# A change to a kernel

A Trainium2 kernel in raw Bass. Each change is traced through the code before it is run; then its result is given, and at the end why.

## The inputs

From the reference program:

~~~python
kernel_name = 'mk_gnn_ffn_d1_gnn_r32_990c88'
~~~

The reference program's inputs, by name, type and shape:

~~~text
x: float32 [3125, 256]
src: int32 [50000]
dst: int32 [50000]
L0_gnn_Wq: float32 [256, 256]
L0_gnn_bq: float32 [256]
L0_gnn_Wk: float32 [256, 256]
L0_gnn_bk: float32 [256]
L0_gnn_Wv: float32 [256, 256]
L0_gnn_bv: float32 [256]
L0_gnn_Wo: float32 [256, 256]
L0_gnn_bo: float32 [256]
L0_gnn_W1: float32 [256, 512]
L0_gnn_b1: float32 [512]
L0_gnn_W2: float32 [512, 256]
L0_gnn_b2: float32 [256]
L0_gnn_bn1_g: float32 [256]
L0_gnn_bn1_b: float32 [256]
L0_gnn_bn2_g: float32 [256]
L0_gnn_bn2_b: float32 [256]
L0_ffn_router_w1: float32 [256, 128]
L0_ffn_router_b1: float32 [128]
L0_ffn_router_w2: float32 [128, 6]
L0_ffn_router_b2: float32 [6]
L0_ffn_expert_w1: float32 [6, 256, 256]
L0_ffn_expert_b1: float32 [6, 256]
L0_ffn_expert_w2: float32 [6, 256, 256]
L0_ffn_expert_b2: float32 [6, 256]
L0_ffn_expert_w3: float32 [6, 256, 256]
L0_ffn_expert_b3: float32 [6, 256]
~~~

## The kernel

This version passes the check below. Parts that the changes do not touch are left out, as marked.

~~~python
from contextlib import ExitStack
import concourse.bass as bass
from concourse import mybir
F32 = mybir.dt.float32
BF16 = mybir.dt.bfloat16
I32 = mybir.dt.int32
ALU = mybir.AluOpType
ACT = mybir.ActivationFunctionType
X = mybir.AxisListType.X
P = 128
N = 3125
D = 256
DC = D // P
HEADS = 8
HD = D // HEADS
E = 50000
NT = -(-N // P)
NTAIL = N - (NT - 1) * P
ET = -(-E // P)
ETAIL = E - (ET - 1) * P
SB = 16
BATCHES = -(-(ET + NT - 1) // SB)
STEPS = BATCHES * SB
TC = 98
TCH = -(-ET // TC)
TB = 4
ROW = D + HEADS
HOME = ROW + HEADS
AGG = HOME
G = 4
NG = SB // G
PARTS = 3
RING = 3
BANKS = 3
BIG = 1e30
FAR = 65536.0
EPS = 1e-5
NEG_SLOPE = 0.2
NC = 448
NCH = -(-N // NC)
NCT = N - (NCH - 1) * NC
FF = 512
FC = FF // P
NEXP = 6
RH = 128
S = 2 * P
ETILES = (2 * N + NEXP * (S - 1)) // S
SLOTC = ETILES * S // P
EMAX = -(-N // S)
WEXP = 2 * DC * D + 2 * DC
def bcast(ap, shape):
    return ap.to_broadcast(shape)
def in_pairs(eng, n, body, peel=1):
    for j in range(min(2 * peel, n)):
        body(j, j % 2)
    if n // 2 > peel:
        with eng.Fori(peel, n // 2) as i:
            body(i * 2, 0)
            body(i * 2 + 1, 1)
    if n % 2 and n > 2 * peel:
        body(n - 1, 0)
class Alloc:
    def __init__(self, nc, ctx, phase):
        self.nc, self.ctx, self.phase = nc, ctx, phase
    def sb(self, name, shape, dt=F32):
        return self.ctx.enter_context(self.nc.sbuf_tensor(f"{self.phase}_{name}", shape, dt))
    def ps(self, name, shape, dt=F32):
        return self.ctx.enter_context(self.nc.psum_tensor(f"{self.phase}_{name}", shape, dt))
    def sem(self, name):
        return self.ctx.enter_context(self.nc.semaphore(f"{self.phase}_{name}"))
def apart(eng, passed):
    eng.sem_inc(passed, 1)
class Chain:
    def __init__(self, eng, sem):
        self.eng, self.sem, self.n = eng, sem, 0
    def link(self, ins):
        self.mark(ins)
        self.join()
    def mark(self, ins):
        ins.then_inc(self.sem, 1)
        self.n = self.n + 1
    def join(self):
        self.eng.wait_ge(self.sem, self.n)
# ... lines 84 to 107 left out
    def _(sp):
        def store_row(j, k):
            sp.wait_ge(row_ready, j + 1)
            sp.dma_start(io["table"][bass.ds(j * P, P), :], qkv[:, k, 2 * D:]).then_inc(row_out[k], 16)
        in_pairs(sp, NT, store_row)
        sp.wait_ge(row_out[0], 16 * ((NT + 1) // 2))
        sp.wait_ge(row_out[1], 16 * (NT // 2))
    @block.gpsimd
    def _(pool):
        def keep_xnT(j, k):
            pool.wait_ge(xnT_ready, j + 1)
            apart(pool, go)
            nc.gpsimd.tensor_copy(xnT[:, :, bass.ds(j * P, P)],
                                  xnT_ring[:, k, :].rearrange("p (c n) -> p c n", c=DC)).then_inc(xnT_kept, 1)
        in_pairs(pool, NT, keep_xnT)
    @block.scalar
    def _(act):
        def normalize(j, k):
            if not isinstance(j, int) or j >= 2:
                act.wait_ge(xnT_done, j - 1)
                apart(act, act_passed)
            row = bass.ds(j, 1)
            nc.scalar.activation(xn[:, k, :], xN[:, row, :].rearrange("p a d -> p (a d)"), ACT.Identity,
                                 bias=offset[:, row], scale=rstd[:, row]).then_inc(xn_ready, 1)
        def evacuate(j, k):
            act.wait_ge(xnT_done, j + 1)
            if not isinstance(j, int) or j >= 2:
                act.wait_ge(xnT_kept, j - 1)
                act.wait_ge(qkv_done, j - 1)
            nc.scalar.copy(xnT_ring[:, k, :], psT[k][:, 0:D]).then_inc(xnT_ready, 1)
        def keep_s(j, k):
            act.wait_ge(row_ready, j + 1)
            apart(act, act_passed)
            nc.scalar.copy(sTab[:, bass.ds(j, 1), :].rearrange("p a h -> p (a h)"), qkv[:, k, 3 * D:]).then_inc(s_kept, 1)
        def step(j, k):
            evacuate(j, k)
            normalize(j + 2, k)
            keep_s(j - 2, k)
# ... lines 146 to 168 left out
        def heads(j, k):
            c.n = base + 2 * j
            dve.wait_ge(qkv_done, j + 1)
            if not isinstance(j, int) or j >= 2:
                dve.wait_ge(row_out[k], (j - k) * 8)
                dve.wait_ge(s_kept, j - 1)
            c.link(nc.vector.tensor_tensor(qkv[:, k, 0:3 * D], psQKV[k][:, 0:3 * D], bias[:], ALU.add))
            c.link(nc.vector.scalar_tensor_tensor(qk[:, k, :], qkv[:, k, 0:D], float(HD) ** -0.5, qkv[:, k, D:2 * D], ALU.mult, ALU.mult))
            nc.vector.tensor_reduce(qkv[:, k, 3 * D:], qk[:, k, :].rearrange("p (h c) -> p h c", h=HEADS), X, ALU.add).then_inc(row_ready, 1)
# ... lines 178 to 180 left out
        def transpose(j, k):
            pe.wait_ge(xn_ready, j + 1)
            if not isinstance(j, int) or j >= 2:
                pe.wait_ge(xnT_ready, j - 1)
            for c in range(DC):
                last = nc.tensor.transpose(psT[k][:, c * P:(c + 1) * P], xn[:, k, c * P:(c + 1) * P], ident[:])
            last.then_inc(xnT_done, 1)
# ... lines 188 to 197 left out
        def step(j, k):
            if not isinstance(j, int) or j + 1 < NT:
                transpose(j + 1, 1 - k)
            product(j, k)
        in_pairs(pe, NT, step)
def plan_steps(nc, a, io, keep, plan, nodes, home):
# ... lines 204 to 257 left out
    LASTP = ET - 1 - (TCH - 1) * TC
# ... lines 259 to 297 left out
    def _(act):
        act.wait_ge(var_ready, 1)
        nc.scalar.activation(xstd[:], xvar[:], ACT.Sqrt).then_inc(std_ready, 1)
# ... lines 301 to 371 left out
        c.mark(nc.vector.tensor_scalar(plan["through"][:], t1[:], -1.0, BIG, ALU.add, ALU.mult))
# ... lines 373 to 390 left out
def load_dense_weights(nc, sp, sem, io, wts):
    for name, key in (("Wo", "wo"), ("W1", "w1"), ("W2", "w2"), ("router_w1", "rw1")):
        sp.dma_start(wts[key][:], io[name].rearrange("(c p) n -> p c n", p=P)).then_inc(sem, 16)
    sp.dma_start(wts["rw2"][:], io["router_w2"]).then_inc(sem, 16)
# ... lines 395 to 402 left out
def run_steps(nc, a, io, keep, plan, home, wts, vself):
    ident, sTab = keep["ident"], keep["sTab"]
    rows = [a.sb(f"rows{i}", [P, SB, AGG]) for i in range(RING)]
    away = a.sb("away", [P, 2, G, P], BF16)
    hot16 = a.sb("hot16", [P, RING, NG, G, P], BF16)
    hotT = a.sb("hotT", [P, 2, G, P], BF16)
    sParts = a.sb("s_parts", [P, NT + 1, PARTS, HEADS], BF16)
# ... lines 410 to 417 left out
    ends = a.sb("ends", [P, 2, SB])
    ahead = [a.sb(f"ahead{i}", [HEADS, SB + 1]) for i in range(RING)]
    behind = a.sb("behind", [HEADS, SB + 1])
    join = a.sb("join_max", [HEADS, 2, SB])
# ... lines 422 to 431 left out
    change = a.sb("change", [1, HEADS])
    ident16 = a.sb("ident16", [P, P], BF16)
    dst = plan["dst"]
    early = vself[:].rearrange("p j d -> p (j d)")
    dstB = early[:, 0:2 * TB * P].rearrange("p (k b s h) -> p k b s h", k=2, b=TB, h=HEADS)
    dstTs, differs = (early[:, n * 2 * TB * P:(n + 1) * 2 * TB * P].rearrange("p (k b e) -> p k b e", k=2, b=TB) for n in (1, 2))
    psHot = [a.ps(f"psHot{i}", [P, G, P], BF16) for i in range(2)]
    psD = a.ps("psD", [P, SB, PARTS * HEADS])
    psHome = [a.ps(f"psHome{i}", [P, 512]) for i in range(BANKS)]
    psJoin = a.ps("psJoin", [P, 512])
    psS = psJoin[:, 0:P]
    psM = psS.rearrange("p (s h) -> p s h", h=HEADS)
    psEnds = psJoin[0:HEADS, 128:128 + 2 * SB].rearrange("p (q s) -> p q s", q=2)
    psOuter = psJoin[:, 192:192 + 2 * SB].rearrange("p (q s) -> p q s", q=2)
    psWas = psJoin[0:1, 256:256 + HEADS]
    psRatio = psJoin[:, 320:320 + HEADS]
    psExp = a.ps("psExp", [P, SB, HEADS])
    psDT = [psHome[i][:].rearrange("p (b e) -> p b e", e=P) for i in range(2)]
    dstB_ready = a.sem("dstB_ready")
    dT_done = a.sem("dT_done")
    dT_copied = a.sem("dT_copied")
    differs_ready = a.sem("differs_ready")
    edge_ready = a.sem("edge_ready")
    gathered = [[a.sem(f"gathered{i}_{g}") for g in range(NG)] for i in range(RING)]
    weights_in = a.sem("weights_in")
    start = a.sem("start")
    away_ready = a.sem("away_ready")
    home_hot_ready = a.sem("home_hot_ready")
    hot_ready = a.sem("hot_ready")
    hotT_done = a.sem("hotT_done")
    hotT_ready = a.sem("hotT_ready")
    sd_done = a.sem("sd_done")
    sd_ready = a.sem("sd_ready")
    ss_ready = a.sem("ss_ready")
    ssT_done = a.sem("ssT_done")
    ssT_ready = a.sem("ssT_ready")
    ends_ready = a.sem("ends_ready")
    ends_done = a.sem("ends_done")
    join_ready = a.sem("join_ready")
    outer_done = a.sem("outer_done")
    runT_ready = a.sem("runT_ready")
    run_done = a.sem("run_done")
    arg_ready = a.sem("arg_ready")
    exp_ready = a.sem("exp_ready")
    was_ready = a.sem("was_ready")
    ratio_ready = a.sem("ratio_ready")
    change_ready = a.sem("change_ready")
    change_done = a.sem("change_done")
    rescaled = a.sem("rescaled")
    msg_ready = a.sem("msg_ready")
    home_done = a.sem("home_done")
    home_added = a.sem("home_added")
    chain = a.sem("dve_chain")
    act_passed = a.sem("act_passed")
    block = a.ctx.enter_context(nc.Block())
    def past(b, first=1):
        return not isinstance(b, int) or b >= first
    def more(b, n):
        return not isinstance(b, int) or b + n < BATCHES
    def in_rounds(eng, body):
        for b in range(BATCHES):
            body(b, b % RING, b // RING)
    def windows(engine, b, g):
        _, w = nc.values_load_multi_w_load_instructions(
            plan["windowI"][0:1, bass.ds(b * SB + g * G, G)], engines=[engine], min_val=0, max_val=NT,
            skip_runtime_bounds_check_because="a step minus its tile is a window")
        return w
    @block.gpsimd
    def _(pool):
        for b in range(BATCHES):
            for s in range(SB):
                if b >= RING and s % G == 0:
                    pool.wait_ge(home_done, (b - RING) * SB + s + G)
                pool.indirect_dma_start(rows[b % RING][:, s, 0:ROW], None, io["table"],
                                        bass.IndirectOffsetOnAxis(plan["srcI"][:, b * SB + s:b * SB + s + 1], 0)).then_inc(gathered[b % RING][s // G], 16)
    @block.sync
    def _(sp):
        load_dense_weights(nc, sp, weights_in, io, wts)
        sp.wait_ge(start, 3)
        sp.dma_start(vself[:], io["table"].rearrange("(j p) n -> p j n", p=P)[:, :, 0:D]).then_inc(weights_in, 16)
        sp.wait_ge(weights_in, 16 * (15 + 2 * NEXP))
    groups = [range(b, min(b + TB, BATCHES)) for b in range(0, BATCHES, TB)]
    def spread_heads(g):
        k, n = g % 2, len(groups[g])
        cols = dst[:, groups[g][0] * SB:(groups[g][-1] + 1) * SB].rearrange("p (b s) -> p b s", s=SB)
        nc.scalar.copy(dstB[:, k, 0:n, :, :], bcast(cols.unsqueeze(3), [P, n, SB, HEADS])).then_inc(dstB_ready, 1)
    def run_edges(act):
        spread_heads(0)
        spread_heads(1)
        for g, members in enumerate(groups):
            k, n = g % 2, len(members)
            act.wait_ge(dT_done, g + 1)
            if g >= 2:
                act.wait_ge(differs_ready, g - 1)
            nc.scalar.copy(dstTs[:, k, 0:n, :], psDT[k][:, 0:n, :]).then_inc(dT_copied, 1)
            if g + 2 < len(groups):
                spread_heads(g + 2)
            act.wait_ge(differs_ready, g + 1)
            nc.scalar.activation(plan["edgeBack"][:, members[0]:members[-1] + 1, P - 1:0:-1], differs[:, k, 0:n, 0:P - 1],
                                 ACT.Copy, scale=-BIG).then_inc(edge_ready, 1)
    @block.scalar
    def _(act):
        def make_hot(x, k, g):
            if past(x, RING):
                act.wait_ge(hotT_done, x * NG - RING * NG + g + 1)
            apart(act, act_passed)
            for s in range(G):
                last = nc.scalar.activation(away[:, g % 2, s, :], plan["iota"][:], ACT.Abs, bias=plan["negRel"][:, bass.ds(x * SB + g * G + s, 1)])
            last.then_inc(away_ready, 1)
            act.wait_ge(away_ready, x * NG + g + 1)
            nc.scalar.activation(hot16[:, k, g, :, :], away[:, g % 2, :, :], ACT.Relu, bias=1.0, scale=-1.0).then_inc(hot_ready, 1)
        def copy_scores(x, k, r):
            for g in range(NG):
                act.wait_ge(gathered[k][g], r * (16 * G) + 16 * G)
            if past(x):
                act.wait_ge(arg_ready, x)
            nc.scalar.copy(ss[:], rows[k][:, :, D:ROW]).then_inc(ss_ready, 1)
        def copy_scores_T(x):
            act.wait_ge(ssT_done, x + 1)
            nc.scalar.copy(ssT[:], psS).then_inc(ssT_ready, 1)
        def copy_hot(x, g):
            act.wait_ge(hotT_done, x * NG + g + 1)
            if past(x) or g >= 2:
                act.wait_ge(sd_done, x * NG + g - 1)
            nc.scalar.copy(hotT[:, g % 2, :, :], psHot[g % 2][:]).then_inc(hotT_ready, 1)
        def exponent(x, k):
            act.wait_ge(was_ready, x + 1)
            nc.scalar.activation(ratio[:], wasr[:], ACT.Exp).then_inc(ratio_ready, 1)
            act.wait_ge(arg_ready, x + 1)
            nc.scalar.activation(psExp[:], ar[:], ACT.Exp).then_inc(exp_ready, 1)
            nc.scalar.activation(rows[k][:, :, D:ROW], ar[:], ACT.Exp).then_inc(exp_ready, 1)
        def home_hot(b, k, g):
            if past(b) or g >= 2:
                act.wait_ge(home_done, b * SB + g * G - G)
            act.wait_ge(hot_ready, b * NG + g + 1)
            nc.scalar.copy(hotHome[:, g % 2, :, :], hot16[:, k, g, :, :]).then_inc(home_hot_ready, 1)
        def batch(b, k, r):
            x, kx = b + 1, (k + 1) % RING
            home_hot(b, k, 1)
            if more(b, 1):
                copy_hot(x, 0)
                copy_hot(x, 1)
            home_hot(b, k, 2)
            if more(b, 1):
                copy_scores(x, kx, r + (k + 1) // RING)
                copy_scores_T(x)
            if more(b, 2):
                make_hot(b + 2, (k + 2) % RING, 0)
            if more(b, 1):
                copy_hot(x, 2)
                copy_hot(x, 3)
            home_hot(b, k, 3)
            if more(b, 2):
                make_hot(b + 2, (k + 2) % RING, 1)
            if more(b, 1):
                exponent(x, kx)
                home_hot(x, kx, 0)
            if more(b, 2):
                make_hot(b + 2, (k + 2) % RING, 2)
                make_hot(b + 2, (k + 2) % RING, 3)
        run_edges(act)
        for g in range(NG):
            make_hot(0, 0, g)
        for g in range(NG):
            copy_hot(0, g)
        copy_scores(0, 0, 0)
        copy_scores_T(0)
        make_hot(1, 1, 0)
        make_hot(1, 1, 1)
        exponent(0, 0)
        home_hot(0, 0, 0)
        make_hot(1, 1, 2)
        make_hot(1, 1, 3)
        in_rounds(act, batch)
    LINKS = 15
    @block.vector
    def _(dve):
        c = Chain(dve, chain)
        nc.vector.tensor_copy(ident16[:], ident[:]).then_inc(start, 1)
        c.link(nc.vector.tensor_copy(sParts[:, :, 0, :], sTab[:]))
        c.link(nc.vector.tensor_tensor(sRest[:], sTab[:], sParts[:, :, 0, :], ALU.subtract))
        c.link(nc.vector.tensor_copy(sParts[:, :, 1, :], sRest[:]))
        c.link(nc.vector.tensor_tensor(sRest[:], sRest[:], sParts[:, :, 1, :], ALU.subtract))
        nc.vector.tensor_copy(sParts[:, :, 2, :], sRest[:]).then_inc(start, 1)
        c.mark(nc.vector.memset(ahead[RING - 1][:, SB:SB + 1], -BIG))
        c.mark(nc.vector.memset(behind[:, SB:SB + 1], -BIG))
        for g, members in enumerate(groups):
            k, n = g % 2, len(members)
            dve.wait_ge(dT_copied, g + 1)
            if g >= 2:
                dve.wait_ge(edge_ready, g - 1)
                c.join()
            nc.vector.tensor_tensor(differs[:, k, 0:n, 0:P - 1], dstTs[:, k, 0:n, 1:P], dstTs[:, k, 0:n, 0:P - 1], ALU.not_equal).then_inc(differs_ready, 1)
            dve.wait_ge(differs_ready, g + 1)
            c.mark(nc.vector.tensor_scalar(plan["edge"][:, members[0]:members[-1] + 1, 1:P], differs[:, k, 0:n, 0:P - 1], -BIG, None, ALU.mult))
        dve.wait_ge(edge_ready, len(groups))
        c.join()
        apart(dve, start)
        base = c.n
        def add_home(b, k, s, w):
            n = b * SB + s
            dve.wait_ge(home_done, n + 1)
            if s:
                dve.wait_ge(home_added, n)
            else:
                dve.wait_ge(rescaled, b * 2 + 2)
            h = home[:, bass.ds(w, 1), :].rearrange("p a d -> p (a d)")
            nc.vector.tensor_tensor(h, h, psHome[(k * SB + s) % BANKS][:, 0:HOME], ALU.add).then_inc(home_added, 1)
        def local_maxima(x):
            c.n = base + x * LINKS
            dve.wait_ge(ssT_ready, x + 1)
            c.link(nc.vector.tensor_tensor_scan(fwd[:], edges_of(x), ssT[:], -BIG, ALU.add, ALU.max))
            c.link(nc.vector.tensor_tensor_scan(local[:, ::-1], back_of(x), fwd[:, ::-1], -BIG, ALU.add, ALU.max))
            nc.vector.tensor_tensor(ends[:], bcast(plan["ofStep"][:].unsqueeze(1), [P, 2, SB]),
                                    bcast(local[:, ::P - 1].unsqueeze(2), [P, 2, SB]), ALU.mult).then_inc(ends_ready, 1)
        def edges_of(x):
            return plan["edge"][:, bass.ds(x, 1), :].rearrange("p a e -> p (a e)")
        def back_of(x):
            return plan["edgeBack"][:, bass.ds(x, 1), :].rearrange("p a e -> p (a e)")
        def join_steps(x, k):
            c.n = base + x * LINKS + 2
            t = bass.ds(x * SB, SB)
            f = ahead[k]
            dve.wait_ge(ends_done, x + 1)
            c.link(nc.vector.tensor_copy(f[:, 0:1], ahead[(k + RING - 1) % RING][:, SB:SB + 1]))
            c.mark(nc.vector.tensor_tensor_scan(f[:, 1:SB + 1], plan["through"][:, t], psEnds[:, 1, :], f[:, 0:1], ALU.add, ALU.max))
            c.link(nc.vector.tensor_tensor_scan(behind[:, SB - 1::-1], plan["throughBack"][:, bass.ds(x, 1), :].rearrange("h a s -> h (a s)"),
                                                psEnds[:, 0, ::-1], -BIG, ALU.add, ALU.max))
            nc.vector.tensor_tensor(join[:, 0, :], f[:, 0:SB], plan["linked"][:, t], ALU.add).then_inc(join_ready, 1)
            nc.vector.tensor_tensor(join[:, 1, :], behind[:, 1:SB + 1], plan["linked"][:, bass.ds(x * SB + 1, SB)], ALU.add).then_inc(join_ready, 1)
        def run_maxima(x):
            c.n = base + x * LINKS + 5
            dve.wait_ge(outer_done, x + 1)
            c.link(nc.vector.tensor_tensor(picked[:], psOuter, bcast(plan["ofStep"][:].unsqueeze(1), [P, 2, SB]), ALU.mult))
            c.link(nc.vector.tensor_reduce(outer[:], picked[:], X, ALU.add))
            c.link(nc.vector.tensor_tensor_scan(fwd[:], edges_of(x), local[:], outer[:, 0:1], ALU.add, ALU.max))
            if past(x):
                dve.wait_ge(run_done, x)
            nc.vector.tensor_tensor_scan(runT[:, ::-1], back_of(x), fwd[:, ::-1], outer[:, 1:2], ALU.add, ALU.max).then_inc(runT_ready, 1)
        def dst_scores(x):
            dve.wait_ge(sd_done, x * NG + NG)
            nc.vector.tensor_reduce(sd[:], psD[:].rearrange("p s (t h) -> p s h t", t=PARTS), X, ALU.add).then_inc(sd_ready, 1)
        def edge_scores(x):
            c.n = base + x * LINKS + 8
            dve.wait_ge(sd_ready, x + 1)
            dve.wait_ge(ss_ready, x + 1)
            if past(x):
                dve.wait_ge(exp_ready, x * 2)
            c.mark(nc.vector.tensor_tensor(at[:], ss[:], sd[:], ALU.add))
            dve.wait_ge(run_done, x + 1)
            c.mark(nc.vector.tensor_tensor(am[:], psM, sd[:], ALU.add))
            c.mark(nc.vector.tensor_tensor(was[:], psWas, sd[0:1, 0, :], ALU.add))
        def leaky_scores(x, k):
            c.n = base + x * LINKS + 11
            c.join()
            c.mark(nc.vector.scalar_tensor_tensor(al[:], at[:], NEG_SLOPE, at[:], ALU.mult, ALU.max))
            c.mark(nc.vector.scalar_tensor_tensor(am[:], am[:], NEG_SLOPE, am[:], ALU.mult, ALU.max))
            c.mark(nc.vector.scalar_tensor_tensor(wasl[:], was[:], NEG_SLOPE, was[:], ALU.mult, ALU.max))
            last = bcast(plan["isLast"][:, bass.ds(x * SB, SB)].unsqueeze(2), [P, SB, HEADS])
            c.mark(nc.vector.tensor_tensor(rows[k][:, :, ROW:AGG], psM, last, ALU.mult))
        def exponents(x):
            c.n = base + x * LINKS + 15
            c.join()
            if past(x):
                dve.wait_ge(ratio_ready, x)
            nc.vector.tensor_tensor(wasr[:], wasl[:], am[0:1, 0, :], ALU.subtract).then_inc(was_ready, 1)
            nc.vector.tensor_tensor(ar[:], al[:], am[:], ALU.subtract).then_inc(arg_ready, 1)
        def messages(b, k, g):
            if g == 0:
                dve.wait_ge(exp_ready, b * 2 + 1)
            v = rows[k][:, g * G:g * G + G, 0:D].rearrange("p s (h c) -> p s h c", h=HEADS)
            ex = bcast(psExp[:, g * G:g * G + G, :].unsqueeze(3), [P, G, HEADS, HD])
            nc.vector.tensor_tensor(v, v, ex, ALU.mult).then_inc(msg_ready, 1)
        def changes(x):
            dve.wait_ge(ratio_ready, x + 1)
            if past(x):
                dve.wait_ge(change_done, x)
            nc.vector.scalar_tensor_tensor(change[:], ratio[:], -1.0, bcast(plan["link"][0:1, bass.ds(x * SB, 1)], [1, HEADS]),
                                           ALU.add, ALU.mult).then_inc(change_ready, 1)
        def rescale(b, w):
            dve.wait_ge(change_done, b + 1)
            if past(b):
                dve.wait_ge(home_added, b * SB)
            h = home[:, bass.ds(w, 1), :].rearrange("p a d -> p (a d)")
            v = h[:, 0:D].rearrange("p (h c) -> p h c", h=HEADS)
            nc.vector.scalar_tensor_tensor(v, bcast(psRatio.unsqueeze(2), [P, HEADS, HD]), 1.0, v, ALU.add, ALU.mult).then_inc(rescaled, 1)
            nc.vector.scalar_tensor_tensor(h[:, D:ROW], psRatio, 1.0, h[:, D:ROW], ALU.add, ALU.mult).then_inc(rescaled, 1)
        def batch(b, k, r):
            x, kx = b + 1, (k + 1) % RING
            w = windows(mybir.EngineType.DVE, b, 0)
            rescale(b, w[0])
            add_home(b, k, 0, w[0])
            messages(b, k, 1)
            add_home(b, k, 1, w[1])
            add_home(b, k, 2, w[2])
            add_home(b, k, 3, w[3])
            if more(b, 1):
                local_maxima(x)
            w = windows(mybir.EngineType.DVE, b, 1)
            add_home(b, k, 4, w[0])
            messages(b, k, 2)
            add_home(b, k, 5, w[1])
            if more(b, 1):
                join_steps(x, kx)
            add_home(b, k, 6, w[2])
            w2 = windows(mybir.EngineType.DVE, b, 2)
            add_home(b, k, 7, w[3])
            if more(b, 1):
                run_maxima(x)
            add_home(b, k, 8, w2[0])
            messages(b, k, 3)
            add_home(b, k, 9, w2[1])
            if more(b, 1):
                dst_scores(x)
            add_home(b, k, 10, w2[2])
            if more(b, 1):
                edge_scores(x)
            add_home(b, k, 11, w2[3])
            if more(b, 1):
                leaky_scores(x, kx)
            w = windows(mybir.EngineType.DVE, b, 3)
            add_home(b, k, 12, w[0])
            if more(b, 1):
                exponents(x)
            add_home(b, k, 13, w[1])
            if more(b, 1):
                changes(x)
                messages(x, kx, 0)
            add_home(b, k, 14, w[2])
            add_home(b, k, 15, w[3])
        local_maxima(0)
        join_steps(0, 0)
        dst_scores(0)
        run_maxima(0)
        edge_scores(0)
        leaky_scores(0, 0)
        exponents(0)
        assert c.n == base + LINKS
        messages(0, 0, 0)
        changes(0)
        in_rounds(dve, batch)
    @block.tensor
    def _(pe):
        def transpose_scores(x):
            pe.wait_ge(ss_ready, x + 1)
            if past(x):
                pe.wait_ge(arg_ready, x)
            nc.tensor.transpose(psS, ss[:].rearrange("p s h -> p (s h)"), ident[:]).then_inc(ssT_done, 1)
        def transpose_hot(x, k, g):
            pe.wait_ge(hot_ready, x * NG + g + 1)
            if past(x) or g >= 2:
                pe.wait_ge(hotT_ready, x * NG + g - 1)
            for s in range(G):
                last = nc.tensor.transpose(psHot[g % 2][:, s, :], hot16[:, k, g, s, :], ident16[:])
            last.then_inc(hotT_done, 1)
        def look_up(x, g):
            w = windows(mybir.EngineType.PE, x, g)
            pe.wait_ge(hotT_ready, x * NG + g + 1)
            if g == 0 and past(x):
                pe.wait_ge(sd_ready, x)
            for s in range(g * G, g * G + G):
                last = nc.tensor.matmul(psD[:, s, :], hotT[:, g % 2, s % G, :],
                                        sParts[:, bass.ds(w[s % G], 1), :, :].rearrange("p a t h -> p (a t h)"), start=True, stop=True)
            last.then_inc(sd_done, 1)
        def step_ends(x):
            pe.wait_ge(ends_ready, x + 1)
            if past(x):
                pe.wait_ge(rescaled, x * 2)
            nc.tensor.matmul(psEnds, plan["ofHead"][:], ends[:], start=True, stop=True).then_inc(ends_done, 1)
        def step_outer(x):
            pe.wait_ge(join_ready, x * 2 + 2)
            nc.tensor.matmul(psOuter, plan["toHead"][:], join[:], start=True, stop=True)
            nc.tensor.matmul(psWas, join[:, 0, 0:1], ident[0:HEADS, 0:HEADS], start=True, stop=True).then_inc(outer_done, 1)
        def transpose_back(x):
            pe.wait_ge(runT_ready, x + 1)
            nc.tensor.transpose(psS, runT[:], ident[:]).then_inc(run_done, 1)
        def spread_change(x):
            pe.wait_ge(change_ready, x + 1)
            pe.wait_ge(home_hot_ready, x * NG + 1)
            nc.tensor.matmul(psRatio, hotHome[0:1, 0, 0, :], change[:], start=True, stop=True).then_inc(change_done, 1)
        def sum_steps(b, k, first, last):
            if first % G == 0:
                pe.wait_ge(exp_ready, b * 2 + 2)
                pe.wait_ge(msg_ready, b * NG + first // G + 1)
                pe.wait_ge(home_hot_ready, b * NG + first // G + 1)
            for s in range(first, last):
                n = b * SB + s
                if past(b) or s >= BANKS:
                    pe.wait_ge(home_added, n + 1 - BANKS)
                nc.tensor.matmul(psHome[(k * SB + s) % BANKS][:, 0:HOME], hotHome[:, s // G % 2, s % G, :], rows[k][:, s, :],
                                 start=True, stop=True).then_inc(home_done, 1)
        def batch(b, k, r):
            x, kx = b + 1, (k + 1) % RING
            if not more(b, 1):
                for g in range(NG):
                    sum_steps(b, k, g * G, g * G + G)
                return
            sum_steps(b, k, 0, 2)
            transpose_hot(x, kx, 0)
            transpose_hot(x, kx, 1)
            sum_steps(b, k, 2, 4)
            transpose_scores(x)
            look_up(x, 0)
            sum_steps(b, k, 4, 6)
            step_ends(x)
            look_up(x, 1)
            sum_steps(b, k, 6, 8)
            step_outer(x)
            transpose_hot(x, kx, 2)
            transpose_hot(x, kx, 3)
            sum_steps(b, k, 8, 9)
            look_up(x, 2)
            look_up(x, 3)
            sum_steps(b, k, 9, 10)
            transpose_back(x)
            sum_steps(b, k, 10, 12)
            sum_steps(b, k, 12, 16)
            spread_change(x)
        pe.wait_ge(start, 2)
        for g, members in enumerate(groups):
            pe.wait_ge(dstB_ready, g + 1)
            if g >= 2:
                pe.wait_ge(dT_copied, g - 1)
            for i in range(len(members)):
                last = nc.tensor.transpose(psDT[g % 2][:, i, :], dstB[:, g % 2, i, :, :].rearrange("p s h -> p (s h)"), ident[:])
            last.then_inc(dT_done, 1)
        pe.wait_ge(dT_copied, len(groups))
        transpose_hot(0, 0, 0)
        transpose_hot(0, 0, 1)
        look_up(0, 0)
        transpose_hot(0, 0, 2)
        look_up(0, 1)
        transpose_hot(0, 0, 3)
        look_up(0, 2)
        look_up(0, 3)
        transpose_scores(0)
        step_ends(0)
        step_outer(0)
        transpose_back(0)
        spread_change(0)
        in_rounds(pe, batch)
MC = 4
W = MC * P
CHUNKS = -(-NT // MC)
LASTT = NT - (CHUNKS - 1) * MC
LASTN = N - (CHUNKS - 1) * W
def in_chunks(eng, body):
    full = CHUNKS - 1
    for m in range(2):
        body(m, m % 2, MC, W)
    with eng.Fori(1, full // 2) as i:
        body(i * 2, 0, MC, W)
        body(i * 2 + 1, 1, MC, W)
    body(full, full % 2, LASTT, LASTN)
def later(m, first):
    return not isinstance(m, int) or m >= first
def merge_attention(nc, a, io, keep, home, vself, wts):
    ident, sTab, xnT = keep["ident"], keep["sTab"], keep["xnT"]
    al = a.sb("alpha", [P, 2, NT, HEADS])
    ex = a.sb("expo", [P, 2, NT, HEADS])
    mx = a.sb("mx", [P, NT, HEADS])
    den = a.sb("den", [P, NT, HEADS])
    attn = a.sb("attn", [P, 2, MC, D])
    selfp = a.sb("selfp", [P, 2, MC, D])
    attnT = a.sb("attnT", [P, 2, DC, W])
    stats = wts["stats1"]
    psT = [[a.ps(f"psAT{k}{i}", [P, 512]) for i in range(2)] for k in range(2)]
    psO = [[a.ps(f"psO{k}{i}", [P, 512]) for i in range(2)] for k in range(2)]
    chain = a.sem("chain")
    arg_ready = a.sem("arg_ready")
    exp_ready = a.sem("exp_ready")
    scales_ready = a.sem("scales_ready")
    self_ready = a.sem("self_ready")
    attn_ready = a.sem("attn_ready")
    aT_done = a.sem("aT_done")
    aT_ready = a.sem("aT_ready")
    proj_done = a.sem("proj_done")
    resid_done = a.sem("resid_done")
    block = a.ctx.enter_context(nc.Block())
    chunks = [(m, m % 2, min(MC, NT - m * MC)) for m in range(CHUNKS)]
    heads = lambda v: v.rearrange("p j (h c) -> p j h c", h=HEADS)
    @block.gpsimd
    def _(pool):
        pool.wait_ge(scales_ready, 1)
        for m, k, tiles in chunks:
            if m >= 2:
                pool.wait_ge(attn_ready, m - 1)
            t = slice(m * MC, m * MC + tiles)
            nc.gpsimd.tensor_tensor(heads(selfp[:, k, 0:tiles, :]), heads(vself[:, t, :]),
                                    bcast(ex[:, 1, t, :].unsqueeze(3), [P, tiles, HEADS, HD]), ALU.mult).then_inc(self_ready, 1)
    @block.scalar
    def _(act):
        act.wait_ge(arg_ready, 1)
        nc.scalar.activation(ex[:], al[:], ACT.Exp).then_inc(exp_ready, 1)
        for m, k, tiles in chunks:
            for c in range(DC):
                act.wait_ge(aT_done, m * DC + c + 1)
                if m >= 2 and c == 0:
                    act.wait_ge(proj_done, (m - 1) * DC)
                nc.scalar.copy(attnT[:, k, c, 0:tiles * P], psT[k][c][:, 0:tiles * P]).then_inc(aT_ready, 1)
    @block.tensor
    def _(pe):
        def transpose(m, k, tiles):
            pe.wait_ge(attn_ready, m + 1)
            for c in range(DC):
                if m >= 2:
                    pe.wait_ge(aT_ready, (m - 2) * DC + c + 1)
                for j in range(tiles):
                    last = nc.tensor.transpose(psT[k][c][:, j * P:(j + 1) * P], attn[:, k, j, c * P:(c + 1) * P], ident[:])
                last.then_inc(aT_done, 1)
        def project(m, k, tiles):
            pe.wait_ge(aT_ready, m * DC + DC)
            for o in range(DC):
                if m >= 2:
                    pe.wait_ge(resid_done, (m - 2) * DC + o + 1)
                for c in range(DC):
                    last = nc.tensor.matmul(psO[k][o][:, 0:tiles * P], wts["wo"][:, c, o * P:(o + 1) * P],
                                            attnT[:, k, c, 0:tiles * P], start=(c == 0), stop=(c == DC - 1))
                last.then_inc(proj_done, 1)
        transpose(*chunks[0])
        for m in range(CHUNKS):
            if m + 1 < CHUNKS:
                transpose(*chunks[m + 1])
            project(*chunks[m])
    @block.vector
    def _(dve):
        c = Chain(dve, chain)
        c.mark(nc.vector.tensor_scalar(al[:, 0], home[:, 0:NT, D:ROW], 0.5, -BIG, ALU.is_lt, ALU.mult))
        c.mark(nc.vector.tensor_tensor(al[:, 1], sTab[:, 0:NT, :], sTab[:, 0:NT, :], ALU.add))
        c.mark(nc.vector.tensor_tensor(den[:], home[:, 0:NT, ROW:HOME], sTab[:, 0:NT, :], ALU.add))
        c.join()
        c.link(nc.vector.tensor_tensor(al[:, 0], al[:, 0], den[:], ALU.add))
        c.link(nc.vector.scalar_tensor_tensor(al[:], al[:], NEG_SLOPE, al[:], ALU.mult, ALU.max))
        c.link(nc.vector.tensor_tensor(mx[:], al[:, 0], al[:, 1], ALU.max))
        nc.vector.tensor_tensor(al[:], al[:], bcast(mx[:].unsqueeze(1), [P, 2, NT, HEADS]), ALU.subtract).then_inc(arg_ready, 1)
        dve.wait_ge(exp_ready, 1)
        c.link(nc.vector.tensor_tensor(den[:], home[:, 0:NT, D:ROW], ex[:, 0], ALU.mult))
        c.link(nc.vector.tensor_tensor(den[:], den[:], ex[:, 1], ALU.add))
        c.link(nc.vector.reciprocal(mx[:], den[:]))
        nc.vector.tensor_tensor(ex[:], ex[:], bcast(mx[:].unsqueeze(1), [P, 2, NT, HEADS]), ALU.mult).then_inc(scales_ready, 1)
        dve.wait_ge(scales_ready, 1)
        def combine(m, k, tiles):
            t = slice(m * MC, m * MC + tiles)
            if m >= 2:
                dve.wait_ge(aT_done, (m - 1) * DC)
            out = attn[:, k, 0:tiles, :]
            c.link(nc.vector.tensor_tensor(heads(out), heads(home[:, t, 0:D]), bcast(ex[:, 0, t, :].unsqueeze(3), [P, tiles, HEADS, HD]), ALU.mult))
            dve.wait_ge(self_ready, m + 1)
            nc.vector.tensor_tensor(out, out, selfp[:, k, 0:tiles, :], ALU.add).then_inc(attn_ready, 1)
        def residual(m, k, tiles):
            for o in range(DC):
                dve.wait_ge(proj_done, m * DC + o + 1)
                h = xnT[:, o, m * W:m * W + tiles * P]
                nc.vector.scalar_tensor_tensor(h, psO[k][o][:, 0:tiles * P], wts["bo"][:, o:o + 1], h, ALU.add, ALU.add).then_inc(resid_done, 1)
            nodes = min(W, N - m * W)
            for o in range(DC):
                dve.wait_ge(resid_done, m * DC + o + 1)
                nc.vector.bn_stats(stats[:, o, m, :], xnT[:, o, m * W:m * W + nodes])
        combine(*chunks[0])
        combine(*chunks[1])
        for m in range(CHUNKS):
            if m + 2 < CHUNKS:
                combine(*chunks[m + 2])
            residual(*chunks[m])
def batch_norm_scale(nc, c, dve, act_sems, stats, norm, gain, shift):
    var_ready, std_ready = act_sems
    for o in range(DC):
        c.mark(nc.vector.bn_aggr(norm["mv"][:, o, :], stats[:, o, :, :]))
    c.join()
    nc.vector.tensor_scalar(norm["var"][:], norm["mv"][:, :, 1], EPS, None, ALU.add).then_inc(var_ready, 1)
    dve.wait_ge(std_ready, 1)
    c.link(nc.vector.reciprocal(norm["var"][:], norm["std"][:]))
    c.link(nc.vector.tensor_tensor(norm["scale"][:], norm["var"][:], gain, ALU.mult))
    c.link(nc.vector.tensor_tensor(norm["var"][:], norm["mv"][:, :, 0], norm["scale"][:], ALU.mult))
    c.link(nc.vector.tensor_tensor(norm["shift"][:], shift, norm["var"][:], ALU.subtract))
def feed_forward(nc, a, io, keep, wts):
# ... lines 1008 to 1038 left out
    def _(pool):
        nc.gpsimd.memset(wts["xN"][:, NT - 1, :], 0.0).then_inc(tail_zero, 1)
    @block.scalar
    def _(act):
        act.wait_ge(var_ready, 1)
        nc.scalar.activation(norm["std"][:], norm["var"][:], ACT.Sqrt).then_inc(std_ready, 1)
        def relu(m, k, tiles, nodes):
            for f in range(FC):
                act.wait_ge(ff_done, m * FC + f + 1)
                if later(m, 2) and f == 0:
                    act.wait_ge(y_done, m * DC - DC)
                nc.scalar.activation(hidden[:, k, f, 0:nodes], psF[f][:, 0:nodes], ACT.Relu,
                                     bias=wts["b1"][:, f:f + 1]).then_inc(relu_done, 1)
        in_chunks(act, relu)
    @block.tensor
    def _(pe):
        def up(m, k, tiles, nodes):
            pe.wait_ge(h_ready, m + 1)
            for f in range(FC):
                if later(m, 1):
                    pe.wait_ge(relu_done, m * FC + f + 1 - FC)
                for c in range(DC):
                    last = nc.tensor.matmul(psF[f][:, 0:nodes], wts["w1"][:, c, f * P:(f + 1) * P],
                                            xnT[:, c, bass.ds(m * W, nodes)], start=(c == 0), stop=(c == DC - 1))
                last.then_inc(ff_done, 1)
        def down(m, k, tiles, nodes):
            for o in range(DC):
                if later(m, 2):
                    pe.wait_ge(y_added, m * DC + o + 1 - 2 * DC)
                for f in range(FC):
                    if o == 0:
                        pe.wait_ge(relu_done, m * FC + f + 1)
                    last = nc.tensor.matmul(psY[2 * k + o][:, 0:nodes], wts["w2"][:, f, o * P:(o + 1) * P],
                                            hidden[:, k, f, 0:nodes], start=(f == 0), stop=(f == FC - 1))
                last.then_inc(y_done, 1)
        def chunk(m, k, tiles, nodes):
            up(m, k, tiles, nodes)
            down(m, k, tiles, nodes)
# ... lines 1077 to 1081 left out
        def normalize(m, k, tiles, nodes):
            for o in range(DC):
                h = xnT[:, o, bass.ds(m * W, nodes)]
                last = nc.vector.tensor_scalar(h, h, norm["scale"][:, o:o + 1], norm["shift"][:, o:o + 1], ALU.mult, ALU.add)
            last.then_inc(h_ready, 1)
        in_chunks(dve, normalize)
        def add(m, k, tiles, nodes):
            for o in range(DC):
                dve.wait_ge(y_done, m * DC + o + 1)
                h = xnT[:, o, bass.ds(m * W, nodes)]
                nc.vector.scalar_tensor_tensor(h, psY[2 * k + o][:, 0:nodes], wts["b2"][:, o:o + 1], h, ALU.add, ALU.add).then_inc(y_added, 1)
                dve.wait_ge(y_added, m * DC + o + 1)
                apart(dve, passed)
                last = nc.vector.bn_stats(wts["stats2"][:, o, bass.ds(m, 1), :].rearrange("p a s -> p (a s)"), h)
        in_chunks(dve, add)
def route_nodes(nc, a, io, keep, wts, routed):
# ... lines 1098 to 1156 left out
    before = a.sb("before", [P, P], BF16)
# ... lines 1158 to 1186 left out
    HOTG = 10
    @block.sync
    def _(sp):
        for m, k, tiles in chunks:
            sp.wait_ge(x2_ready, m + 1)
            sp.dma_start(io["x2"][m * W:m * W + tiles * P, :].rearrange("(j p) d -> p j d", p=P), x2[:, k, 0:tiles, :]).then_inc(x2_out[k], 16)
        sp.wait_ge(x2_out[0], 16 * ((CHUNKS + 1) // 2))
        sp.wait_ge(x2_out[1], 16 * (CHUNKS // 2))
# ... lines 1195 to 1212 left out
        def shift_y(m, k, tiles):
            if m >= 2:
                act.wait_ge(yT_done, m - 1)
            for o in range(DC):
                last = nc.scalar.activation(y[:, k, o, 0:tiles * P], xnT[:, o, m * W:m * W + tiles * P], ACT.Identity,
                                            bias=norm["shift"][:, o:o + 1], scale=norm["scale"][:, o:o + 1])
            last.then_inc(y_ready, 1)
        def ln_std(m, k, tiles):
            act.wait_ge(var_ready, m + 2)
            t = slice(m * MC, m * MC + tiles)
            nc.scalar.activation(sdv[:, t], va[:, t], ACT.Sqrt).then_inc(std_ready, 1)
        def copy_x2T(m, k, tiles):
            for c in range(DC):
                act.wait_ge(x2T_done, m * DC + c + 1)
                if m >= 2 and c == 0:
                    act.wait_ge(r_done, m - 1)
                nc.scalar.copy(x2T[:, k, c, 0:tiles * P], psX[c][:, 0:tiles * P]).then_inc(x2T_ready, 1)
        def router_relu(m, k, tiles):
            act.wait_ge(r_done, m + 1)
            if m >= 2:
                act.wait_ge(l_done, m - 1)
            nc.scalar.activation(rh[:, k, 0:tiles * P], psR[:, 0:tiles * P], ACT.Relu, bias=wts["rb1"][:, 0:1]).then_inc(r_relu, 1)
# ... lines 1235 to 1248 left out
        def transpose_y(m, k, tiles):
            pe.wait_ge(y_ready, m + 1)
            if m >= 2:
                pe.wait_ge(x1_ready, m)
            for j in range(tiles):
                for c in range(DC):
                    last = nc.tensor.transpose(psY[k][j // 2][:, (j % 2) * D + c * P:(j % 2) * D + (c + 1) * P], y[:, k, c, j * P:(j + 1) * P], ident[:])
            last.then_inc(yT_done, 1)
        def transpose_x2(m, k, tiles):
            pe.wait_ge(x2_ready, m + 1)
            for c in range(DC):
                if m >= 1:
                    pe.wait_ge(x2T_ready, (m - 1) * DC + c + 1)
                for j in range(tiles):
                    last = nc.tensor.transpose(psX[c][:, j * P:(j + 1) * P], x2[:, k, j, c * P:(c + 1) * P], ident[:])
                last.then_inc(x2T_done, 1)
        def router(m, k, tiles):
            pe.wait_ge(x2T_ready, m * DC + DC)
            if m >= 1:
                pe.wait_ge(r_relu, m)
            for c in range(DC):
                last = nc.tensor.matmul(psR[:, 0:tiles * P], wts["rw1"][:, c, :], x2T[:, k, c, 0:tiles * P], start=(c == 0), stop=(c == DC - 1))
            last.then_inc(r_done, 1)
        def logits(m, k, tiles):
            pe.wait_ge(r_relu, m + 1)
            for j in range(tiles):
                t = m * MC + j
                last = nc.tensor.matmul(psL[:, t * 8:t * 8 + NEXP], rh[:, k, j * P:(j + 1) * P], wts["rw2"][:], start=True, stop=True)
            last.then_inc(l_done, 1)
# ... lines 1278 to 1414 left out
def run_experts(nc, a, io, keep, wts, routed):
# ... lines 1416 to 1418 left out
    GRING = 3
# ... lines 1420 to 1446 left out
    def expert(engine, i):
        _, e = nc.values_load_multi_w_load_instructions(
            expertI[0:1, i:i + 1], engines=[engine], min_val=0, max_val=NEXP - 1,
            skip_runtime_bounds_check_because="the smaller of a count of experts and the last expert")
        return e[0]
# ... lines 1452 to 1471 left out
        def gather(i):
            if i >= GRING:
                pool.wait_ge(xT_done, i - GRING + 1)
            for b in range(2):
                col = 2 * i + b
                pool.indirect_dma_start(xg[:, i % GRING, b, :], None, io["x2"],
                                        bass.IndirectOffsetOnAxis(gatherI[:, col:col + 1], 0)).then_inc(gathered[i % GRING], 16)
        def scatter(i):
            for b in range(2):
                col = 2 * i + b
                pool.wait_ge(zo_ready, col + 1)
                pool.indirect_dma_start(io["mixed"], bass.IndirectOffsetOnAxis(scatterI[:, col:col + 1], 0),
                                        zo[:, i % 2, b, :], None).then_inc(zo_out[i % 2], 16)
# ... lines 1485 to 1494 left out
        def keep_T(i):
            act.wait_ge(xT_done, i + 1)
            if i >= 2:
                act.wait_ge(up_done, 2 * (i - 1))
            nc.scalar.copy(xgT[:, i % 2, :, :].rearrange("p c s -> p (c s)"), psT[i % 2][:]).then_inc(xT_ready, 1)
# ... lines 1500 to 1515 left out
    def _(dve):
        c = Chain(dve, chain)
        def weights(i):
            e = expert(mybir.EngineType.DVE, i)
            if i >= 2:
                dve.wait_ge(mid_done, 2 * (i - 1))
                dve.wait_ge(mid_relu, 2 * (i - 1))
            nc.vector.tensor_copy(wbuf[:, i % 2, :], ew12[:, bass.ds(e, 1), :].rearrange("p a n -> p (a n)")).then_inc(w_ready, 1)
            return e
        def rows_out(i, e):
            if i >= 2:
                dve.wait_ge(zo_out[i % 2], 32 * (i // 2))
            for b in range(2):
                dve.wait_ge(e_done, 2 * i + b + 1)
                nc.vector.tensor_tensor(zo[:, i % 2, b, :], psE[b][:, 0:D],
                                        eb3[:, bass.ds(e, 1), :].rearrange("p a n -> p (a n)"), ALU.add).then_inc(zo_ready, 1)
# ... lines 1532 to 1549 left out
    def _(pe):
        def transpose(i):
            pe.wait_ge(gathered[i % GRING], 32 * (i // GRING + 1))
            if i >= 2:
                pe.wait_ge(xT_ready, i - 1)
            for c in range(DC):
                for b in range(2):
                    last = nc.tensor.transpose(psT[i % 2][:, c * S + b * P:c * S + (b + 1) * P], xg[:, i % GRING, b, c * P:(c + 1) * P], ident[:])
            last.then_inc(xT_done, 1)
# ... lines 1559 to 1573 left out
        def rows(i):
            e = expert(mybir.EngineType.PE, i)
            pe.wait_ge(mid_relu, 2 * i + 2)
            for b in range(2):
# ... lines 1578 to 1592 left out
def build(nc, io):
    with ExitStack() as ctx:
        a = Alloc(nc, ctx, "all")
        io["table"] = nc.dram_tensor("node_table", [NT * P, ROW], F32, kind="Internal").ap()
        io["x2"] = nc.dram_tensor("x2_rows", [NT * P, D], F32, kind="Internal").ap()
        io["mixed"] = nc.dram_tensor("expert_rows", [(2 * NT + SLOTC) * P, D], F32, kind="Internal").ap()
        keep = dict(xnT=a.sb("xnT", [P, DC, NT * P]), sTab=a.sb("sTab", [P, NT + 1, HEADS]), ident=a.sb("ident", [P, P]))
        wts = dict(wo=a.sb("wo", [P, DC, D]), w1=a.sb("w1", [P, DC, FF]), w2=a.sb("w2", [P, FC, D]),
                   rw1=a.sb("rw1", [P, DC, RH]), rw2=a.sb("rw2", [RH, NEXP]), rb1=a.sb("rb1", [RH, 1]),
                   rb2=a.sb("rb2", [P, NEXP]), eb1=a.sb("eb1", [P, NEXP, DC]), eb2=a.sb("eb2", [P, NEXP, DC]),
# ... lines 1603 to 1614 left out
                            through=b.sb("through", [HEADS, STEPS]), throughBack=b.sb("throughBack", [HEADS, BATCHES, SB]),
# ... lines 1616 to 1642 left out
_GNN = ["Wq", "bq", "Wk", "bk", "Wv", "bv", "Wo", "bo", "W1", "b1", "W2", "b2", "bn1_g", "bn1_b", "bn2_g", "bn2_b"]
_FFN = ["router_w1", "router_b1", "router_w2", "router_b2", "expert_w1", "expert_b1", "expert_w2", "expert_b2",
        "expert_w3", "expert_b3"]
_INS = {"x": "x", "src": "src", "dst": "dst"} | {f"L0_gnn_{n}": n for n in _GNN} | {f"L0_ffn_{n}": n for n in _FFN}
def kernel(**inputs):
    import numpy as _np
    import concourse.bacc as _bacc
    from concourse import mybir as _mybir
    from concourse.bass_utils import run_bass_kernel_spmd as _run
    nc = _bacc.Bacc("TRN2", target_bir_lowering=False, num_devices=1)
    arrays, io = {}, {}
    for name, short in _INS.items():
        a = _np.ascontiguousarray(inputs[name])
        arrays[f"in_{name}_dram"] = a
        io[short] = nc.dram_tensor(f"in_{name}_dram", a.shape, _mybir.dt.from_np(a.dtype), kind="ExternalInput").ap()
    io["out"] = nc.dram_tensor("out_0_dram", (N, D), _mybir.dt.float32, kind="ExternalOutput").ap()
# ... lines 1659 to 1662 left out
~~~

## The check

Each version is built for the chip and then run in the instruction-level simulator with its race detector on. The run must end, and the outputs must be finite and agree with the reference within bounds. A version can fail by a data race, a semaphore race, a deadlock, NaN or inf, wrong values, a read of memory that it has not written, or a refusal by the build. The simulator fills memory that was never written with NaN and refuses most reads of bytes that still belong to an earlier tile. The race detector takes semaphore waits and drains, with what follows from them, as order. Queue order serves between TensorE's matmuls and transposes, except in the row-tile case below; on another engine it does not order a compute instruction's write after an earlier compute instruction's read, whatever the distance. It also counts as data races, when nothing orders them, two engines on one PSUM bank and 32-partition quadrant, reads included; two matmuls from different row tiles of one tiling mode into one bank and quadrant; and two Pool instructions in which different Q7 cores both read or both write the same 16 partitions, the cores being counted from each operand's start partition. A wait on an engine's compute instruction covers its earlier compute instructions. Most reads of SBUF or PSUM bytes last written under another tensor's name are refused, padding included.

## Change 1, to the kernel above

~~~diff
--- before.py
+++ after.py
@@ -569,25 +569,24 @@
             x, kx = b + 1, (k + 1) % RING
             home_hot(b, k, 1)
             if more(b, 1):
+                copy_scores(x, kx, r + (k + 1) // RING)
                 copy_hot(x, 0)
                 copy_hot(x, 1)
+                copy_scores_T(x)
             home_hot(b, k, 2)
-            if more(b, 1):
-                copy_scores(x, kx, r + (k + 1) // RING)
-                copy_scores_T(x)
             if more(b, 2):
                 make_hot(b + 2, (k + 2) % RING, 0)
+                make_hot(b + 2, (k + 2) % RING, 1)
             if more(b, 1):
                 copy_hot(x, 2)
                 copy_hot(x, 3)
             home_hot(b, k, 3)
             if more(b, 2):
-                make_hot(b + 2, (k + 2) % RING, 1)
+                make_hot(b + 2, (k + 2) % RING, 2)
             if more(b, 1):
+                home_hot(x, kx, 0)
                 exponent(x, kx)
-                home_hot(x, kx, 0)
             if more(b, 2):
-                make_hot(b + 2, (k + 2) % RING, 2)
                 make_hot(b + 2, (k + 2) % RING, 3)
         run_edges(act)
         for g in range(NG):
@@ -718,47 +717,48 @@
             nc.vector.scalar_tensor_tensor(h[:, D:ROW], psRatio, 1.0, h[:, D:ROW], ALU.add, ALU.mult).then_inc(rescaled, 1)
         def batch(b, k, r):
             x, kx = b + 1, (k + 1) % RING
-            w = windows(mybir.EngineType.DVE, b, 0)
-            rescale(b, w[0])
-            add_home(b, k, 0, w[0])
+            w0 = windows(mybir.EngineType.DVE, b, 0)
+            rescale(b, w0[0])
+            add_home(b, k, 0, w0[0])
             messages(b, k, 1)
-            add_home(b, k, 1, w[1])
-            add_home(b, k, 2, w[2])
-            add_home(b, k, 3, w[3])
+            add_home(b, k, 1, w0[1])
+            add_home(b, k, 2, w0[2])
             if more(b, 1):
                 local_maxima(x)
-            w = windows(mybir.EngineType.DVE, b, 1)
-            add_home(b, k, 4, w[0])
+            w1 = windows(mybir.EngineType.DVE, b, 1)
+            add_home(b, k, 3, w0[3])
             messages(b, k, 2)
-            add_home(b, k, 5, w[1])
+            add_home(b, k, 4, w1[0])
             if more(b, 1):
                 join_steps(x, kx)
-            add_home(b, k, 6, w[2])
-            w2 = windows(mybir.EngineType.DVE, b, 2)
-            add_home(b, k, 7, w[3])
+            add_home(b, k, 5, w1[1])
+            add_home(b, k, 6, w1[2])
             if more(b, 1):
                 run_maxima(x)
+            w2 = windows(mybir.EngineType.DVE, b, 2)
+            add_home(b, k, 7, w1[3])
+            messages(b, k, 3)
             add_home(b, k, 8, w2[0])
-            messages(b, k, 3)
+            if more(b, 1):
+                dst_scores(x)
             add_home(b, k, 9, w2[1])
             if more(b, 1):
-                dst_scores(x)
+                edge_scores(x)
             add_home(b, k, 10, w2[2])
             if more(b, 1):
-                edge_scores(x)
+                leaky_scores(x, kx)
+            w3 = windows(mybir.EngineType.DVE, b, 3)
             add_home(b, k, 11, w2[3])
             if more(b, 1):
-                leaky_scores(x, kx)
-            w = windows(mybir.EngineType.DVE, b, 3)
-            add_home(b, k, 12, w[0])
-            if more(b, 1):
                 exponents(x)
-            add_home(b, k, 13, w[1])
+            add_home(b, k, 12, w3[0])
             if more(b, 1):
                 changes(x)
+            add_home(b, k, 13, w3[1])
+            if more(b, 1):
                 messages(x, kx, 0)
-            add_home(b, k, 14, w[2])
-            add_home(b, k, 15, w[3])
+            add_home(b, k, 14, w3[2])
+            add_home(b, k, 15, w3[3])
         local_maxima(0)
         join_steps(0, 0)
         dst_scores(0)
@@ -784,8 +784,7 @@
             for s in range(G):
                 last = nc.tensor.transpose(psHot[g % 2][:, s, :], hot16[:, k, g, s, :], ident16[:])
             last.then_inc(hotT_done, 1)
-        def look_up(x, g):
-            w = windows(mybir.EngineType.PE, x, g)
+        def look_up(x, g, w):
             pe.wait_ge(hotT_ready, x * NG + g + 1)
             if g == 0 and past(x):
                 pe.wait_ge(sd_ready, x)
@@ -829,23 +828,24 @@
             sum_steps(b, k, 0, 2)
             transpose_hot(x, kx, 0)
             transpose_hot(x, kx, 1)
+            transpose_scores(x)
+            w0, w1 = (windows(mybir.EngineType.PE, x, g) for g in (0, 1))
             sum_steps(b, k, 2, 4)
-            transpose_scores(x)
-            look_up(x, 0)
+            look_up(x, 0, w0)
             sum_steps(b, k, 4, 6)
             step_ends(x)
-            look_up(x, 1)
+            look_up(x, 1, w1)
+            w2, w3 = (windows(mybir.EngineType.PE, x, g) for g in (2, 3))
             sum_steps(b, k, 6, 8)
             step_outer(x)
             transpose_hot(x, kx, 2)
             transpose_hot(x, kx, 3)
             sum_steps(b, k, 8, 9)
-            look_up(x, 2)
-            look_up(x, 3)
+            look_up(x, 2, w2)
+            look_up(x, 3, w3)
             sum_steps(b, k, 9, 10)
             transpose_back(x)
-            sum_steps(b, k, 10, 12)
-            sum_steps(b, k, 12, 16)
+            sum_steps(b, k, 10, 16)
             spread_change(x)
         pe.wait_ge(start, 2)
         for g, members in enumerate(groups):
@@ -858,12 +858,12 @@
         pe.wait_ge(dT_copied, len(groups))
         transpose_hot(0, 0, 0)
         transpose_hot(0, 0, 1)
-        look_up(0, 0)
+        look_up(0, 0, windows(mybir.EngineType.PE, 0, 0))
         transpose_hot(0, 0, 2)
-        look_up(0, 1)
+        look_up(0, 1, windows(mybir.EngineType.PE, 0, 1))
         transpose_hot(0, 0, 3)
-        look_up(0, 2)
-        look_up(0, 3)
+        look_up(0, 2, windows(mybir.EngineType.PE, 0, 2))
+        look_up(0, 3, windows(mybir.EngineType.PE, 0, 3))
         transpose_scores(0)
         step_ends(0)
         step_outer(0)
~~~

### Trace

1. The diff, hunk by hunk.
 - ACT `batch`: `copy_scores` goes ahead of `copy_hot(x, 0)`, and `copy_scores_T` goes ahead of `home_hot(b, k, 2)`. `make_hot(b + 2, .., 1)` and `(.., 2)` come earlier, and `home_hot(x, kx, 0)` precedes `exponent`. Touched, among others: ss, ssT, hotT, psHot, hot16, away, hotHome, psS.
 - DVE `batch`: the pieces for x move about one `add_home` earlier, `messages(b, k, 3)` stays ahead of `add_home` 8, and `messages(x, kx, 0)` follows `add_home` 13. Windows get the names w0 to w3.
 - PE `look_up` takes w as an argument.
 - PE `batch`: `transpose_scores(x)` moves ahead of `sum_steps(b, k, 2, 4)`, window loads move, and the 10..12 and 12..16 sums become one call. Touched, among others: psJoin, psHome, psD.
 - PE prologue: windows are passed inline, in the same order.

2. ACT, away and hot16. Could `make_hot(b+2, 1)` overwrite away slot 1 under an unfinished Relu? Each `make_hot` waits `away_ready` for its own Abs, which covers earlier ACT instructions. The wait inside make_hot g+1 therefore covers the Relu of g before g+2 writes that slot. The order of g remains 0, 1, 2, 3. The hot16 slot (b+2)%3 was last read by `home_hot(b-1, k, 3)` on ACT and by PE. `act.wait_ge(away_ready, ...)` covers the first and `hotT_done` the second. Both hold.

3. ACT, hotHome. `home_hot(x, kx, 0)` waits `home_done >= x*16 - 4`, which for x=1 is 12. Slot 0 was last read by sums 8..11 of b, so it is free. `spread_change(x)` waits both `change_ready` and `home_hot_ready`, so either order of the two ACT pieces serves it.

4. ss and ssT. `copy_scores(1)` waits `arg_ready >= 1`, i.e. `exponents(0)` is done. That follows `edge_scores(0)`, which read ss, and it follows `run_done`, hence PE's score transpose. ssT was read by `local_maxima(0)`, also before `exponents(0)`. Neither buffer is overwritten early.

5. Does the new order deadlock? Middle batch b, home counts relative to 16b.
 - PE sums 0 and 1 need home_added -2 and -1. `transpose_scores(x)` needs ACT `copy_scores(x)`, whose `arg_ready >= x` is from the previous batch.
 - DVE `local_maxima(x)` after add 2 needs `ssT_ready`. ACT reaches it once `copy_hot(x, 1)` has sd_done 4x, also from the previous batch.
 - PE sum 5 needs home_added 3, and DVE supplies it before `join_steps(x)`, which needs `step_ends`. DVE add 4 needs only sum 4.
 - PE sum 7 needs home_added 5. `run_maxima` after add 6 needs `step_outer`, which follows sum 7. Add 6 needs home_done 7. This moves.
 - `dst_scores` after add 8 needs look_up 3, behind sum 8 (home_added 6). `edge_scores` after add 9 needs `transpose_back` behind sum 9 (home_added 7). `home_hot(x, .., 0)` needs sum 11 (home_added 9). `changes(x)` waits ratio from `exponent(x)`, itself fed by `exponents(x)`.
 No cycle appears. In the last batch all x pieces are skipped, and PE returns after its four groups.

6. DVE home adds. Each `add_home(b, k, s, w)` still uses its own window (3 with w0[3], 7 with w1[3], 11 with w2[3]), and `home_added` still counts in order. The `c.n` values are set inside each piece, and the order local, join, run, edge, leaky, exponents is kept, so chain counts 0..15 agree with LINKS = 15. The numbering holds.

7. PE, psJoin. `psS = psJoin[:, 0:P]` and `psRatio = psJoin[:, 320:320 + HEADS]` lie in one 2 KiB tensor, one bank, on all four quadrants. The Trainium skill's PSUM page says a TensorE write and a VectorE read of one bank and quadrant collide even at disjoint columns. Question: what orders the moved `transpose_scores(x)` after DVE's `rescale(b, w)`, which reads psRatio twice?
 - Before the change, sum 3 stood ahead of the transpose, with `pe.wait_ge(home_added, n + 1 - BANKS)` = 16b + 1. That is `add_home(b, k, 0)`, which waits `rescaled, b * 2 + 2`. So both rescale reads had finished.
 - Now only sums 0 and 1 stand ahead. Sum 1 waits home_added 16b - 1, or nothing in batch 0 because s < BANKS.

8. Other routes for b = 0, x = 1. The PE waits before the transpose are: exp_ready 2, msg_ready 1, home_hot_ready 1, hot_ready 6, hotT_ready up to 4, ss_ready 2 and arg_ready 1.
 - msg_ready 1 is `messages(0, 0, 0)`, issued by DVE before `changes(0)` and `rescale(0)`.
 - ss_ready 2 comes from ACT after `home_hot(0, 0, 1)` (hot_ready only in batch 0), gathered[1] and arg_ready 1. None of these follows rescale.
 - hot_ready and hotT_ready come from ACT's prologue; the latest DVE event there is was_ready/arg_ready 1.
 - Pool's gather of batch 1 has no wait, since b < RING.
 `rescale(0)` itself waits `change_done >= 1`, from `spread_change(0)`, the PE instruction just before `in_rounds`. It therefore starts in the same stretch as sums 0 and 1 and the transposes. No wait leads from `rescaled` 1 or 2 to `transpose_scores(1)`. The `pe.wait_ge(rescaled, x * 2)` sits in `step_ends`, issued later. The pair is unordered.

9. Middle batch b = 5: home_hot(5, .., 1) waits home_done 80 and sum 81 waits home_added 79. Both precede `rescale(5)`, which waits home_added 80 and change_done 6. The gap recurs every batch. ACT's `copy_scores_T(x)` reads psS after `ssT_done` alone, so it too is unordered against `rescale(b)`, a second pair on the same bank.

10. Remaining psJoin pairs: `step_ends` waits `rescaled`, `step_outer` waits join_ready after the psEnds scans, `transpose_back` waits runT_ready after the psOuter read, and `spread_change` waits change_ready after the psM and psWas reads. All are closed.

11. PE windows. w0..w3 are four-register lists loaded from `plan["windowI"]` at the same x and g and used after loading. Nothing is wrong in the printed lines.

12. Weighing: no cycle, no wrong index, no unwritten read. The one fault is the missing order between `transpose_scores(x)` (and `copy_scores_T`) and the psRatio reads of `rescale(b)` in the psJoin bank, first at b = 0. The detector judges by waits, so a report is expected whatever the timing. The forecast is a PSUM bank data race.

Verdict before the run: it fails with a data race (chance of passing: 5 in 100).

### Result

The version failed with a data race.

~~~text
PsumBankConflict: PSUM bank conflict (core 0): PE WRITE(steps_psJoin) and the earlier DVE READ(steps_psJoin) both use PSUM bank 6, partitions 0-31, and nothing orders them: the earlier instruction is DVE instruction #235 and engine PE is only synchronized with DVE instructions through #233.
Prior Instruction I-3935 : DVE TensorScalarPtr out=[dt.float32@edges_home_set:R[DVE_tmp_3933][[7072, 128], [1, 8]]] in=[dt.float32@steps_psJoin_set+320:[[512, 128], [1, 8]], 1, dt.float32@edges_home_set:R[DVE_tmp_3933][[7072, 128], [1, 8]]] op0=AluOpType.add reverse0=False op1=AluOpType.mult reverse1=False apply_transpose=False is_tensor_scalar_addr=False is_scalar_tensor_tensor=True is_tensor_tensor_scan=False negate_second_output=False  update:S[steps_rescaled]++1
Current Instruction I-10326 :  PE Matmult wait:S[steps_arg_ready]>=1 out=[dt.float32@steps_psJoin_set:[[512, 128], [1, 128]]] in=[dt.float32@all_ident_set:[[128, 128], [1, 128]], dt.float32@steps_ss_set:[[128, 128], [1, 128]]] start_tensor_calc=True stop_tensor_calc=True is_transpose=True tile_size=(128, 128) tile_position=(0, 0)  update:S[steps_ssT_done]++1
~~~

## Trying a fix

Steps 7 and 8 found it: the DVE read at `steps_psJoin_set+320`, #235, is the second `psRatio` read of `rescale(0)`. The PE transpose I-10326 waits `steps_arg_ready>=1`, so it is `transpose_scores(1)`; PE is ordered only through #233. It needs `rescaled` at 2x.

~~~diff
--- before.py
+++ after.py
@@ -777,4 +777,5 @@
             if past(x):
                 pe.wait_ge(arg_ready, x)
+                pe.wait_ge(rescaled, x * 2)
             nc.tensor.transpose(psS, ss[:].rearrange("p s h -> p (s h)"), ident[:]).then_inc(ssT_done, 1)
         def transpose_hot(x, k, g):
~~~

With x = b + 1, count 2x means both reads of `rescale(b)` are done; `copy_scores_T(x)` inherits that through `ssT_done`. `rescale(b)` needs only `change_done` b + 1 and `home_added` 16b, both fed by PE work ahead of batch b, so the wait closes no cycle. The moved pieces keep their own waits, and each PSUM tensor has its bank. The remaining risk is a second race in the reordered batches that this stop hid. Chance of passing: 90 in 100.

The patched version failed with a data race.

~~~text
RaceCondition: Single-core race (core 0)
READ(steps_hotHome) without proper synchronization with prior op WRITE(steps_hotHome) which is Activation instruction #166, but this READ is only synchronized with Activation instructions through #165.
Prior Instruction I-2159 : ACT TensorCopy wait:S[steps_hot_ready]>=4 out=[dt.float32@steps_hotHome_set+512:[[1024, 128], [1, 512]]] in=[dt.bfloat16@steps_hot16_set+1536:[[6144, 128], [1, 512]]]  update:S[steps_home_hot_ready]++1
Current Instruction I-10527 :  PE Matmult wait:S[steps_home_added]>=10 out=[dt.float32@steps_psHome0_set:[[512, 128], [1, 272]]] in=[dt.float32@steps_rows0_set+3264:[[4352, 128], [1, 272]], dt.float32@steps_hotHome_set+512:[[1024, 128], [1, 128]]] start_tensor_calc=True stop_tensor_calc=True tile_size=(128, 128) tile_position=(0, 0)  update:S[steps_home_done]++1
~~~

### A second try, on top of the first

The first try closed its pair: the stop is now I-10527, behind the transpose I-10326. A second fault that it hid shows. The matmul waits `steps_home_added>=10`, so 12 + 1 - 3 makes it sum 12 of batch 0; rows0 at 3264 = 12 * 272 and hotHome at 512 agree. The prior write waits `steps_hot_ready>=4`: it is `home_hot(0, 0, 3)`, #166, while PE is ordered through #165. `sum_steps` waits for a group only when `first % G == 0`. The change merged 10..12 and 12..16 into `sum_steps(b, k, 10, 16)`; 10 % 4 is 2, so group 3 loses `home_hot_ready` 4b + 4 and `msg_ready` 4b + 4. A call must start at 12. Splitting this one suffices: 0, 4 and 8 already begin calls, and the last batch steps by G.

~~~diff
--- before.py
+++ after.py
@@ -847,5 +847,6 @@
             sum_steps(b, k, 9, 10)
             transpose_back(x)
-            sum_steps(b, k, 10, 16)
+            sum_steps(b, k, 10, 12)
+            sum_steps(b, k, 12, 16)
             spread_change(x)
         pe.wait_ge(start, 2)
~~~

The call starting at 12 waits `home_hot_ready` 4b + 4 and `msg_ready` 4b + 4, so both operands of sums 12 to 15 are written first. ACT's `home_hot(b, k, 3)` needs sum 7 and its group's hot16; DVE's `messages(b, k, 3)` stands before `add_home` 8, which sum 12 needs counted through 9 anyway. No cycle follows. The other reordered buffers recount as ordered; a further hidden race is the remaining risk. Chance of passing: 91 in 100.

The patched version passed the check.

The run confirms that the `rescaled` wait and the split of the sums remove both reports; the patched version was not run on a chip. Both faults are cured. Given up are the transpose's overlap with `rescale(b)` and the merged call. "A call must start at 12" is too strong: the group test could instead stand inside the loop of `sum_steps`. The restored `msg_ready` wait adds nothing, since sum 12's `home_added` wait already covers `messages(b, k, 3)`.

## Why change 1 failed

Two engines on one PSUM bank and quadrant must be ordered even at disjoint columns; the check and the Trainium skill's PSUM page agree on it. The passing kernel ran sum 3 ahead of the transpose, and its `home_added` wait led back to `rescaled`. On a chip, overlapping accesses would raise `PSUM_COLLISION`, and the page gives mostly wrong data for colliding reads.

The second fault has its own rule: a matmul that reads SBUF written by another engine needs a wait that reaches that write. In the passing kernel the call that began at 12 made the group 3 wait on `home_hot_ready`. The `home_added` waits of sums 12 and up to 15 cannot be relied on for it: the wait of sum 12 follows DVE's home adds through 9, and nothing that DVE waits for by then needs ACT's copy for group 3. A chip could then read `hotHome` before the copy had landed and sum with old values.

The trace in hindsight. The forecast named the first stop rightly. Steps 7 and 8 decided it.

Step 12 is false: "The one fault is the missing order". The second run showed another, in the merged sums call. Step 1 recorded the merge and no later step tested its guard; the patched version splits the call again.

Step 1 is false on "`messages(b, k, 3)` stays ahead of `add_home` 8": it stood after `add_home` 8 and moved ahead.

The `copy_scores_T` pair in step 9 follows from the printed waits but no message names it. In the patched version the `rescaled` wait before the transpose, then `ssT_done`, orders it.

To carry over. When a PE write moves ahead of a block of matmuls, list the waits inside that block and check which one ordered the other engines' reads and writes of any column in the same PSUM bank and quadrant. When two calls merge, list the waits that a guard such as `first % G == 0` made at the second call's first index, and check that the merged call or another wait still supplies the order they gave.
